# A change to a kernel

A Trainium2 kernel in raw Bass. Each change is traced through the code before it is run; then its result is given, and at the end why.

## The inputs

From the reference program:

~~~python
kernel_name = 'mk_seq_preln_d2_jaxref_r8_393f93'
~~~

The reference program's inputs, by name, type and shape:

~~~text
L0_attn_x: float32 [16, 512, 128]
L0_attn_w_dw: float32 [128, 3]
L0_attn_w_pw: float32 [128, 128]
L0_attn_w_qkv: float32 [384, 128]
L0_attn_w_o: float32 [128, 128]
L0_attn_w_gate: float32 [128, 128]
L0_attn_b_gate: float32 [128]
L0_attn_ln_g: float32 [128]
L0_attn_ln_b: float32 [128]
L0_attn_w_moe_gate: float32 [4, 128]
L0_attn_w1: float32 [4, 512, 128]
L0_attn_b1: float32 [4, 512]
L0_attn_w2: float32 [4, 128, 512]
L0_attn_b2: float32 [4, 128]
L0_ffn_gate_w: float32 [8, 128]
L0_ffn_expert_w1: float32 [8, 128, 256]
L0_ffn_expert_w2: float32 [8, 256, 128]
L0_ffn_ln_gamma: float32 [128]
L0_ffn_ln_beta: float32 [128]
L1_attn_Wq: float32 [128, 128]
L1_attn_Wk: float32 [128, 128]
L1_attn_Wv: float32 [128, 128]
L1_ffn_wr: float32 [128, 8]
L1_ffn_br: float32 [8]
L1_ffn_w1: float32 [8, 128, 512]
L1_ffn_b1: float32 [8, 512]
L1_ffn_w2: float32 [8, 512, 128]
L1_ffn_b2: float32 [8, 128]
~~~

## The kernel

This version passes the check below. Parts that the changes do not touch are left out, as marked.

~~~python
from contextlib import ExitStack
import numpy as np
import concourse.bass as bass
from concourse import mybir
F32 = mybir.dt.float32
F32R = mybir.dt.float32r
BF16 = mybir.dt.bfloat16
I32 = mybir.dt.int32
U32 = mybir.dt.uint32
ALU = mybir.AluOpType
ACT = mybir.ActivationFunctionType
AX = mybir.AxisListType
P = 128
BATCHES = 16
SEQ = 512
CT = SEQ // P
TOKENS = BATCHES * SEQ
TILES = TOKENS // P
HEADS, HD = 16, 8
MOE = 4
MOE_CHUNKS = 512 // P
EXPERTS = 8
LN_EPS = 1e-5
ROW = 260
COL_X, COL_TV, COL_ID = 128, 256, 257
SLOT = 256
# ... lines 27 to 41 left out
        at += n
    return at
NW = _columns()
# ... lines 45 to 51 stand in the diff
        at += n
    return at
NCONST = _const_columns()
def program(nc, x, wsmall, consts, w1t, w2t, wr0, wr1, br2, out):
    rows_dram = [nc.dram_tensor(f"rows{i}", (ROWS, ROW), F32, kind="Internal").ap() for i in range(2)]
    mid_dram = nc.dram_tensor("mid", (TOKENS, P), F32, kind="Internal").ap()
    with ExitStack() as ctx:
        def sb(name, shape, dt=F32):
            return ctx.enter_context(nc.sbuf_tensor(name, shape, dt))
# ... lines 61 to 63 left out
        before = sb("before", [P, P], BF16)
# ... lines 65 to 70 left out
        PS = ctx.enter_context(nc.psum_tensor("PS", [P, 8, 512], F32))
        def w(name):
            a, b = WCOLS[name]
            return W[:, a:b]
        def c(name):
            a, b = CCOLS[name]
            return C[:, a:b]
# ... lines 78 to 82 left out
        with ExitStack() as front, ExitStack() as sems:
            H = front.enter_context(nc.sbuf_tensor("H", [P, TOKENS], F32))
# ... lines 85 to 87 left out
            mixture(sems=sems, H=H, LG=LG, w1t=w1t, w2t=w2t, rows=rows_dram[0], scattered=scattered[0], **slots, **shared)
        clear_semaphores(nc)
        with ExitStack() as sems:
            routed(0, sems=sems, rows=rows_dram[0], weights=wr0, b2=None, dest=mid_dram, stored=stored[0], **slots, **shared)
# ... lines 92 to 98 left out
def after_previous(eng, sem, b, per=1):
    if not (isinstance(b, int) and b == 0):
        eng.wait_ge(sem, b * per)
# ... lines 102 to 104 left out
def setup(nc, sems, wsmall, consts, W, C, X, w, c, PS, before, ones, minus_half, eps, scratch):
    with ExitStack() as ctx:
        sem = lambda n: sems.enter_context(nc.semaphore(n))
        weights_in, consts_in, made = sem("weights_in"), sem("consts_in"), sem("made")
        block = ctx.enter_context(nc.Block())
        @block.sync
        def _(sp):
            sp.dma_start(W[:, :], wsmall).then_inc(weights_in, 16)
            sp.dma_start(C[:, :], consts).then_inc(consts_in, 16)
            sp.wait_ge(weights_in, 16)
            sp.wait_ge(consts_in, 16)
        @block.vector
        def _(dve):
# ... lines 118 to 122 left out
            nc.vector.tensor_copy(before[:, :], c("before"))
            dve.wait_ge(weights_in, 16)
            nc.vector.tensor_scalar(w("b_gate"), w("b_gate"), 0.5, None, ALU.mult)
            nc.vector.tensor_scalar(w("o"), w("o"), 0.5, None, ALU.mult).then_inc(made, 1)
def attention_front(nc, sems, X, w, c, PS, before, ones, minus_half, eps, scratch, H, LG, x):
    with ExitStack() as ctx:
        def sb(name, shape, dt=F32):
            return ctx.enter_context(nc.sbuf_tensor(name, shape, dt))
        def sem(name):
            return sems.enter_context(nc.semaphore("a_" + name))
# ... lines 133 to 137 left out
        carrier = sb("carrier", [P, CT])
        x1c = sb("x1c", [P, SEQ])
        xnT = sb("xnT", [P, SEQ + 2])
# ... lines 141 to 157 stand in the diff
        rdT = spread
        attn = sb("attn", [P, SEQ])
        th = sb("th", [P, SEQ])
# ... lines 161 to 167 left out
        minus_one = sb("minus_one", [P, 1])
        x_in = sem("x_in"); zeroed = sem("zeroed"); act_const = sem("act_const")
        ln1 = sem("ln1"); ln1_stats = sem("ln1_stats"); ve1_done = sem("ve1_done"); rstd1_ready = sem("rstd1_ready")
        xn_ready = sem("xn_ready"); xnT_psum = sem("xnT_psum"); xnT_ready = sem("xnT_ready")
        conv = sem("conv"); pw_psum = sem("pw_psum"); x1_ready = sem("x1_ready")
# ... lines 173 to 179 stand in the diff
        state_psum = sem("state_psum"); state_ready = sem("state_ready")
        den_psum = sem("den_psum"); den_step = sem("den_step"); spread_ready = sem("spread_ready"); rdT_psum = sem("rdT_psum"); rdT_ready = sem("rdT_ready")
        num_psum = sem("num_psum"); attn_ready = sem("attn_ready"); gate_psum = sem("gate_psum")
        wo_psum = sem("wo_psum"); th_ready = sem("th_ready"); x2_step = sem("x2_step")
        x2_psum = sem("x2_psum"); ln2 = sem("ln2"); ln2_stats = sem("ln2_stats"); ve2_done = sem("ve2_done")
        rstd2_ready = sem("rstd2_ready"); z_ready = sem("z_ready"); zT_psum = sem("zT_psum"); h_ready = sem("h_ready")
# ... lines 186 to 200 stand in the diff
            with eng.Fori(0, (BATCHES - 4) // 2) as i:
                for u in range(2):
                    b = i * 2 + (2 + u)
                    steps(b, u, b + 2, b + 1, b + (-1))
            steps(BATCHES - 2, 0, None, BATCHES - 1, BATCHES - 3)
            steps(BATCHES - 1, 1, None, None, BATCHES - 2)
            steps(None, 0, None, None, BATCHES - 1)
        @block.sync
        def _(sp):
            def load(b):
# ... lines 211 to 219 stand in the diff
        def _(pool):
            nc.gpsimd.memset(minus_one[:, :], -1.0).then_inc(act_const, 1)
# ... lines 222 to 224 left out
            nc.gpsimd.memset(vm[:, :, :, :, :], 0.0).then_inc(zeroed, 1)
            def inverse_deviation(b, stats_ready, mean_var, sums, done, result, ready):
                pool.wait_ge(stats_ready, b + 1)
# ... lines 228 to 244 stand in the diff
                    pool.wait_ge(x1_ready, f + 1)
                    if c_ is not None:
                        pool.wait_ge(gate_psum, c_ + 1)
                    nc.gpsimd.tensor_tensor(delta[:, 1 - u, 1:], x1T[:, 1 - u, 1:], x1T[:, 1 - u, 0:SEQ - 1],
                                            ALU.subtract).then_inc(delta_ready, 1)
            stages(pool, steps)
        @block.tensor
        def _(pe):
            def turn_xn(b):
                pe.wait_ge(xn_ready, b + 1)
                after_previous(pe, v_ready, b)
                for t in range(CT):
                    mm = nc.tensor.transpose(PS[:, 0, t * P:(t + 1) * P], xn[:, t, :], ident)
                mm.then_inc(xnT_psum, 1)
            def pointwise(b):
                pe.wait_ge(conv, 3 * b + 3)
# ... lines 261 to 274 stand in the diff
                    mm = nc.tensor.matmul(PS[:, 0, t * P:(t + 1) * P], x1T[:, u, t * P:(t + 1) * P],
                                          w("v"), start=True, stop=True)
                mm.then_inc(v_psum, 1)
            def turn_k(b, u):
                pe.wait_ge(phi_ready, 2 * b + 2)
# ... lines 280 to 298 stand in the diff
                    pe.wait_ge(den_step, 2 * b + 1)
                else:
# ... lines 301 to 321 stand in the diff
                for t in range(CT):
                    mm = nc.tensor.matmul(PS[:, 6, P + t * HEADS:P + (t + 1) * HEADS], prod[:, t * P:(t + 1) * P],
                                          c("heads"), start=False, stop=True, skip_group_check=True)
                mm.then_inc(den_psum, 1)
            def turn_spread(b):
                pe.wait_ge(spread_ready, b + 1)
                after_previous(pe, lg_ready, b)
                for t in range(CT):
                    mm = nc.tensor.transpose(PS[:, 7, t * P:(t + 1) * P], spread[:, t * P:(t + 1) * P], ident)
                mm.then_inc(rdT_psum, 1)
            def gate(b, u):
                pe.wait_ge(rdT_ready, b + 1)
                pe.wait_ge(delta_ready, b + 1)
                nc.tensor.matmul(PS[:, 7, :], w("gate"), delta[:, u, :], start=True, stop=True).then_inc(gate_psum, 1)
            def project_out(b):
                pe.wait_ge(attn_ready, b + 1)
                pe.wait_ge(th_ready, b + 1)
                nc.tensor.matmul(PS[:, 7, :], w("o"), attn[:, :], start=True, stop=True).then_inc(wo_psum, 1)
            def turn_x2(b):
                pe.wait_ge(x2_step, 2 * b + 2)
                for t in range(CT):
                    mm = nc.tensor.transpose(PS[:, 7, t * P:(t + 1) * P], x2T[:, t * P:(t + 1) * P], ident)
                mm.then_inc(x2_psum, 1)
            def turn_z(b):
                pe.wait_ge(z_ready, b + 1)
                for t in range(CT):
                    mm = nc.tensor.transpose(PS[:, 7, t * P:(t + 1) * P], z[:, t, :], ident)
                mm.then_inc(zT_psum, 1)
            def logits(b):
                pe.wait_ge(h_ready, b + 1)
                for t in range(CT):
# ... lines 353 to 402 stand in the diff
            nc.scalar.preload_act_table(ACT.Exp)
            act.wait_ge(act_const, 1)
            act.wait_ge(zeroed, 1)
            def copy_xnT(b):
                act.wait_ge(xnT_psum, b + 1)
                after_previous(act, x1_ready, b)
                nc.scalar.activation(xnT[:, 2:], PS[:, 0, :], ACT.Copy).then_inc(xnT_ready, 1)
                act.wait_ge(xnT_ready, b + 1)
# ... lines 411 to 417 stand in the diff
                    src = PS[:, 0, t * P:(t + 1) * P].rearrange("p (g j m) -> p j g m", j=4, m=HD)
                    ins = nc.scalar.activation(diagonal(vm, u, t), src, ACT.Copy)
# ... lines 420 to 433 stand in the diff
                                     ACT.Copy).then_inc(ktok_ready, 1)
            def spread_out(b):
                act.wait_ge(den_step, 2 * b + 2)
                nc.scalar.activation(spread[:, :].rearrange("p (h m) -> p h m", m=HD),
                                     den[:, 1, :].unsqueeze(2).to_broadcast([P, CT * HEADS, HD]),
                                     ACT.Copy).then_inc(spread_ready, 1)
            def copy_rdT(b):
                act.wait_ge(rdT_psum, b + 1)
                nc.scalar.activation(rdT[:, :], PS[:, 7, :], ACT.Copy).then_inc(rdT_ready, 1)
            def gate_tanh(b):
                act.wait_ge(gate_psum, b + 1)
                nc.scalar.activation(th[:, :], PS[:, 7, :], ACT.Tanh, bias=w("b_gate"), scale=0.5).then_inc(th_ready, 1)
            def scale_h(b):
                act.wait_ge(zT_psum, b + 1)
                nc.scalar.activation(H[:, bass.ds(b * SEQ, SEQ)], PS[:, 7, :], ACT.Identity, bias=w("ln_b"), scale=w("ln_g"))
                nc.scalar.activation(h[:, :], PS[:, 7, :], ACT.Identity, bias=w("ln_b"), scale=w("ln_g")).then_inc(h_ready, 1)
            def copy_logits(b):
# ... lines 451 to 474 stand in the diff
            stages(act, steps)
        @block.vector
        def _(dve):
            def stats(b):
# ... lines 479 to 483 left out
                for t in range(CT):
                    ins = nc.vector.bn_aggr(mv[:, t, :], st[:, t, :])
                ins.then_inc(ln1_stats, 1)
            def normalise(b):
                dve.wait_ge(rstd1_ready, b + 1)
                for t in range(CT):
                    xt = X[:, bass.ds(b * CT + t, 1), :].rearrange("p o d -> p (o d)")
                    ins = nc.vector.tensor_scalar(xn[:, t, :], xt, mv[:, t, 0:1], rstd[:, t:t + 1],
                                                  ALU.subtract, ALU.mult)
                ins.then_inc(xn_ready, 1)
            def convolve(b):
                for k in (1, 2):
                    dve.wait_ge(conv, 3 * b + k)
                    nc.vector.scalar_tensor_tensor(y[:, k % 2, :], xnT[:, k:k + SEQ], w("dw")[:, k:k + 1],
# ... lines 498 to 526 stand in the diff
                dve.wait_ge(state_psum, 3 * b + t + 1)
                nc.vector.tensor_tensor(state[:, t, :], PS[:, 6, 0:P], c("block"), ALU.mult).then_inc(state_ready, 1)
            def invert(b):
                dve.wait_ge(den_psum, b + 1)
# ... lines 531 to 543 stand in the diff
                nc.vector.tensor_tensor(attn[:, :], PS[:, 5, :], rdT[:, :], ALU.mult).then_inc(attn_ready, 1)
            def close(b):
                dve.wait_ge(wo_psum, b + 1)
                dve.wait_ge(th_ready, b + 1)
                nc.vector.scalar_tensor_tensor(x2T[:, :], th[:, :], 1.0, PS[:, 7, :], ALU.add, ALU.mult).then_inc(x2_step, 1)
                dve.wait_ge(x2_step, 2 * b + 1)
                dve.wait_ge(x1_copied, b + 1)
                nc.vector.tensor_tensor(x2T[:, :], x2T[:, :], x1c[:, :], ALU.add).then_inc(x2_step, 1)
            def stats2(b):
# ... lines 553 to 556 left out
                for t in range(CT):
                    ins = nc.vector.bn_aggr(mv2[:, t, :], st2[:, t, :])
                ins.then_inc(ln2_stats, 1)
            def residual2(b):
                nc.vector.tensor_tensor(tokens(X, b), tokens(X, b), PS[:, 7, :].rearrange("p (c d) -> p c d", c=CT),
                                        ALU.add)
            def normalise2(b):
                dve.wait_ge(rstd2_ready, b + 1)
                for t in range(CT):
# ... lines 566 to 614 stand in the diff
        def sb(name, shape, dt=F32):
            return ctx.enter_context(nc.sbuf_tensor("m_" + name, shape, dt))
        def sem(name):
            return sems.enter_context(nc.semaphore("m_" + name))
# ... lines 619 to 624 left out
        gate = sb("gate", [P, TILES, MOE])
# ... lines 626 to 637 left out
        parts = sem("parts")
# ... lines 639 to 644 left out
        block = ctx.enter_context(nc.Block())
        ident = c("ident")
        N = MOE * MOE_CHUNKS
        routing = Routing(0, ctx, nc, sems, X, w, c, PS, before, ones, minus_half, eps, scratch, rows, slot_row, slot_expert,
# ... lines 649 to 701 left out
        def _(pe):
# ... lines 703 to 730 left out
            def back(b, e):
# ... lines 732 to 734 left out
                for t in range(CT):
                    mm = nc.tensor.matmul(PS[:, 7, t * P:(t + 1) * P], oe[:, e % 2, t * P:(t + 1) * P], ident,
                                          is_transpose=True, start=(e == 0 and t == 0), stop=(e == MOE - 1),
                                          skip_group_check=True)
# ... lines 739 to 812 left out
        def _(dve):
# ... lines 814 to 836 left out
            def split_rows(b, v):
                rows = H[:, bass.ds(b * SEQ, SEQ)]
# ... lines 839 to 882 left out
class Routing:
    def __init__(self, layer, ctx, nc, sems, X, w, c, PS, before, ones, minus_half, eps, scratch, rows, slot_row, slot_expert,
                 bank, scattered, x_ready):
        self.layer, self.nc, self.X, self.c, self.before, self.ones = layer, nc, X, c, before, ones
        self.minus_half, self.eps, self.scratch, self.rows = minus_half, eps, scratch, rows
# ... lines 888 to 890 left out
        self.bias = w("br1")
        self.bank = PS[:, bank, :]
        def sb(name, shape, dt=F32):
            return ctx.enter_context(nc.sbuf_tensor(f"r{layer}_" + name, shape, dt))
        def sem(name):
            return sems.enter_context(nc.semaphore(f"r{layer}_" + name))
# ... lines 897 to 944 left out
        self.exp_ready = sem("exp_ready")
# ... lines 946 to 982 left out
        scores = self.bank[:, 0:CT * EXPERTS].rearrange("p (t e) -> p t e", t=CT)
# ... lines 984 to 1102 left out
            mm = nc.tensor.transpose(self.bank[:, t * P:(t + 1) * P], self.row[:, u, t, 0:P], self.c("ident"))
# ... lines 1104 to 1143 left out
def routed(layer, nc, sems, X, w, c, PS, before, ones, minus_half, eps, scratch, rows, weights, b2, dest, slot_row, slot_expert, stored):
    chunks = (2, 4)[layer]
    B1 = 2 * chunks * P
    with ExitStack() as ctx:
        def sb(name, shape, dt=F32):
            return ctx.enter_context(nc.sbuf_tensor(f"f{layer}_" + name, shape, dt))
        def sem(name):
            return sems.enter_context(nc.semaphore(f"f{layer}_" + name))
# ... lines 1152 to 1174 left out
        block = ctx.enter_context(nc.Block())
        ident = c("ident")
# ... lines 1177 to 1185 left out
        def since(s, n):
            return not isinstance(s, int) or s >= n
# ... lines 1188 to 1269 left out
        def _(act):
# ... lines 1271 to 1287 left out
            def gate(s, u, turn):
# ... lines 1289 to 1292 left out
                for a in range(2):
                    ins = nc.scalar.activation(y[:, v, a, :], PS[:, 6 + v, a * P:(a + 1) * P], ACT.Copy,
                                               scale=row[:, u, a, COL_TV:COL_TV + 1])
# ... lines 1296 to 1307 left out
        def _(dve):
# ... lines 1309 to 1317 left out
            def statistics(s, u):
# ... lines 1319 to 1327 left out
                for a in range(2):
                    ins = nc.vector.bn_aggr(mv[:, v, a, :], st[:, v, a, :])
                ins.then_inc(mv_ready, 1)
            def close(s, u):
                v = u % 2
                dve.wait_ge(mv_ready, s + 1)
                for a in range(2):
                    ins = nc.vector.scalar_tensor_tensor(centred[:, v, a, :], y[:, v, a, :], mv[:, v, a, 0:1], w("gamma"),
# ... lines 1336 to 1340 left out
                for a in range(2):
                    ins = nc.vector.scalar_tensor_tensor(res[:, u, a, :], centred[:, v, a, :], rstd[:, v, a:a + 1],
# ... lines 1343 to 1355 left out
def softmax_attention(nc, sems, X, w, c, PS, before, ones, minus_half, eps, scratch, mid, rows, slot_row, slot_expert, scattered):
    with ExitStack() as ctx:
        def sb(name, shape, dt=F32):
            return ctx.enter_context(nc.sbuf_tensor("s_" + name, shape, dt))
        def sem(name):
            return sems.enter_context(nc.semaphore("s_" + name))
# ... lines 1362 to 1382 left out
        block = ctx.enter_context(nc.Block())
        ident = c("ident")
# ... lines 1385 to 1399 left out
        def steps(eng, *which):
            return lambda b, u, turn: [lambda step=step: step(eng, b, u, turn) for step in which]
# ... lines 1402 to 1426 left out
        def _(pe):
            nc.tensor.matmul(PS[:, 1, 0:P], w("q1"), w("k1"), start=True, stop=True).then_inc(qk_psum, 1)
            def f(b, u):
# ... lines 1430 to 1435 left out
                def project():
# ... lines 1437 to 1445 left out
            def a(b, u, nxt, sent):
# ... lines 1447 to 1463 left out
                def weigh(t):
# ... lines 1465 to 1497 left out
        def _(act):
# ... lines 1499 to 1510 left out
            def a(b, u, nxt, sent):
                def exps(t):
# ... lines 1513 to 1536 left out
        def _(dve):
            dve.wait_ge(qk_psum, 1)
            nc.vector.tensor_copy(qk[:, :], PS[:, 1, 0:P]).then_inc(qk_ready, 1)
            def f(b, u):
                def stats():
# ... lines 1542 to 1545 left out
                    for t in range(CT):
                        ins = nc.vector.bn_aggr(mv[:, t, :], st[:, t, :])
                    ins.then_inc(ln_stats, 1)
                def normalise():
                    dve.wait_ge(rstd_ready, b + 1)
                    for t in range(CT):
                        xt = X[:, bass.ds(b * CT + t, 1), :].rearrange("p o d -> p (o d)")
                        ins = nc.vector.tensor_scalar(xn[:, t, :], xt, mv[:, t, 0:1], rstd[:, t:t + 1],
                                                      ALU.subtract, ALU.mult)
                    ins.then_inc(xn_ready, 1)
                return [stats, normalise]
            def a(b, u, nxt, sent):
# ... lines 1558 to 1572 left out
                def invert():
                    dve.wait_ge(prob_ready, CT * b + CT)
                    nc.vector.reciprocal(inverse[:, 0, :], total[:, :]).then_inc(inv_step, 1)
                    dve.wait_ge(inv_step, 2 * b + 1)
                    nc.vector.tensor_scalar(inverse[:, 1, :], inverse[:, 0, :], float(P) ** -0.5, None,
                                            ALU.mult).then_inc(inv_step, 1)
                def add_residual():
                    dve.wait_ge(inv_step, 2 * b + 2)
                    dve.wait_ge(out_psum, CT * b + CT)
                    for t in range(CT):
                        xt = X[:, bass.ds(b * CT + t, 1), :].rearrange("p o d -> p (o d)")
                        ins = nc.vector.scalar_tensor_tensor(xt, PS[:, 6, t * P:(t + 1) * P], inverse[:, 1, t:t + 1], xt,
                                                             ALU.mult, ALU.add)
                    ins.then_inc(x_ready, 1)
# ... lines 1587 to 1600 left out
                invert()
                add_residual()
# ... lines 1603 to 1621 stand in the diff
    t["sel"] = sel.reshape(P, -1)
    t["ids"] = p[:, None] + P * np.arange(TILES)[None, :]
    t["iota"] = np.broadcast_to(np.arange(EXPERTS), (P, EXPERTS))
    t["region"] = np.broadcast_to(REGION * np.arange(EXPERTS), (P, EXPERTS))
    t["slots"] = np.broadcast_to(np.arange(NSLOT), (P, NSLOT))
# ... lines 1627 to 1638 stand in the diff
        "router0": i["L0_ffn_gate_w"].T, "q1": i["L1_attn_Wq"], "k1": i["L1_attn_Wk"], "v1": i["L1_attn_Wv"].T,
        "router1": i["L1_ffn_wr"], "br1": rows(i["L1_ffn_br"]),
        "gamma": rows(i["L0_ffn_ln_gamma"]), "beta": rows(i["L0_ffn_ln_beta"]),
    }
    wsmall = np.concatenate([t[n] for n in WCOLS], axis=1)
# ... lines 1644 to 1664 left out
~~~

## The check

Each version is built for the chip and then run in the instruction-level simulator with its race detector on. The run must end, and the outputs must be finite and agree with the reference within bounds. A version can fail by a data race, a semaphore race, a deadlock, NaN or inf, wrong values, a read of memory that it has not written, or a refusal by the build. The simulator fills memory that was never written with NaN and refuses most reads of bytes that still belong to an earlier tile. The race detector takes semaphore waits and drains, with what follows from them, as order. Queue order serves between TensorE's matmuls and transposes, except in the row-tile case below; on another engine it does not order a compute instruction's write after an earlier compute instruction's read, whatever the distance. It also counts as data races, when nothing orders them, two engines on one PSUM bank and 32-partition quadrant, reads included; two matmuls from different row tiles of one tiling mode into one bank and quadrant; and two Pool instructions in which different Q7 cores both read or both write the same 16 partitions, the cores being counted from each operand's start partition. A wait on an engine's compute instruction covers its earlier compute instructions. Most reads of SBUF or PSUM bytes last written under another tensor's name are refused, padding included.

## Change 1, to the kernel above

~~~diff
--- before.py
+++ after.py
@@ -45,7 +45,7 @@
 CCOLS = {}
 def _const_columns():
     at = 0
-    for name, n in [("ident", P), ("cos", SEQ), ("sin", SEQ), ("tri", P), ("block", P), ("group", 4),
+    for name, n in [("ident", P), ("cos", SEQ), ("sin", SEQ), ("tri", P), ("block", P),
                     ("heads", HEADS), ("sel", MOE * P), ("before", P), ("ids", TILES), ("iota", EXPERTS),
                     ("region", EXPERTS), ("slots", NSLOT)]:
         CCOLS[name] = (at, at + n)
@@ -141,17 +141,19 @@
         y = sb("y", [P, 2, SEQ])
         x1T = sb("x1T", [P, 2, SEQ])
         delta = sb("delta", [P, 2, SEQ])
-        rot = sb("rot", [P, 2, SEQ])
-        ex = sb("ex", [P, SEQ])
+        rot = sb("rot", [P, 2, 2, SEQ])
+        ex = sb("ex", [P, 2, SEQ])
         qphi = sb("qphi", [P, 2, SEQ])
         kphi = sb("kphi", [P, 2, SEQ])
         vt = sb("vt", [P, 2, CT, P])
         vm = sb("vm", [P, 2, CT, 4, P])
         ktok = sb("ktok", [P, CT - 1, P])
-        qm = sb("qm", [P, 2, 4, SEQ])
+        parts = sb("parts", [P, 2, 2, SEQ], F32R)
+        kr = sb("kr", [P, 2, 4, SEQ], F32R)
+        qr = sb("qr", [P, 2, 4, SEQ], F32R)
         kp = sb("kp", [P, SEQ])
         prod = sb("prod", [P, SEQ])
-        am = sb("am", [P, 3, 4 * P])
+        am = sb("am", [P, 4, 4 * P])
         state = sb("state", [P, CT - 1, P])
         den = sb("den", [P, 2, CT * HEADS])
         spread = sb("spread", [P, SEQ])
@@ -173,7 +175,8 @@
         delta_ready = sem("delta_ready")
         qk_psum = sem("qk_psum"); qk_read = sem("qk_read"); rot_step = sem("rot_step"); exp_ready = sem("exp_ready")
         phi_ready = sem("phi_ready"); v_psum = sem("v_psum"); v_ready = sem("v_ready")
-        kT_psum = sem("kT_psum"); ktok_ready = sem("ktok_ready"); qm_ready = sem("qm_ready")
+        kT_psum = sem("kT_psum"); ktok_ready = sem("ktok_ready"); hi_ready = sem("hi_ready"); parts_ready = sem("parts_ready")
+        q_stacked = sem("q_stacked"); k_stacked = sem("k_stacked")
         x1_copied = sem("x1_copied"); carried = sem("carried")
         kp_ready = sem("kp_ready"); prod_ready = sem("prod_ready")
         scores_psum = sem("scores_psum"); am_ready = sem("am_ready"); am_used = sem("am_used")
@@ -186,15 +189,17 @@
         lg_psum = sem("lg_psum"); lg_ready = sem("lg_ready")
         block = ctx.enter_context(nc.Block())
         ident = c("ident")
-        SCORE_BANK = [3, 4] * 4 + [1, 2, 3, 4] * 2
+        COPIES = 16 * 3 * 4
         def diagonal(t, u, tile):
             base = t[:, u, tile, 0, 0:1]
             ap = [list(base.ap[0]), [P + HD, 4], [4 * HD, 4], [1, HD]]
             return bass.AP(tensor=base.tensor, offset=base.offset, ap=ap)
         def tokens(t, b):
             return t[:, bass.ds(b * CT, CT), :]
+        def since(b, n):
+            return not isinstance(b, int) or b >= n
         def stages(eng, steps):
-            steps(None, 0, 0, None, None)
+            steps(None, 1, 0, None, None)
             steps(None, 1, 1, 0, None)
             steps(0, 0, 2, 1, None)
             steps(1, 1, 3, 2, 0)
@@ -211,9 +216,21 @@
                 after_previous(sp, x_in, b, 16)
                 src = x[bass.ds(b, 1), :, :].rearrange("o (c p) d -> p (o c) d", p=P)
                 sp.dma_start(X[:, bass.ds(b * CT, CT), :], src).then_inc(x_in, 16)
+            def stack(b, u):
+                for which, (dst, order, signal) in enumerate([(qr, (0, 1, 0), q_stacked), (kr, (0, 0, 1), k_stacked)]):
+                    sp.wait_ge(parts_ready, 2 * b + which + 1)
+                    if since(b, 2):
+                        sp.wait_ge(scores_psum, 16 * (b + (-1)))
+                    for slot, part in enumerate(order):
+                        for j in range(4):
+                            rows = slice(32 * j + HD * slot, 32 * j + HD * slot + HD)
+                            sp.dma_start(dst[rows, u, :, :].bitcast(F32),
+                                         parts[32 * j:32 * j + 32, which, part, :].bitcast(F32)).then_inc(signal, 16)
             def steps(b, u, n, f, c_):
                 if n is not None:
                     load(n)
+                if f is not None:
+                    stack(f, 1 - u)
             stages(sp, steps)
             sp.wait_ge(x_in, 16 * BATCHES)
         @block.gpsimd
@@ -228,17 +245,25 @@
                 nc.gpsimd.tensor_tensor(sums[:, :], mean_var[:, :, 1], eps[:, 0:CT], ALU.add).then_inc(done, 1)
                 pool.wait_ge(done, b + 1)
                 nc.gpsimd.tensor_tensor(result[:, :], sums[:, :], minus_half[:, :], ALU.pow).then_inc(ready, 1)
+            def low_part(b, u, which, full):
+                pool.wait_ge(hi_ready, 2 * b + which + 1)
+                nc.gpsimd.tensor_tensor(parts[:, which, 1, :], full[:, u, :], parts[:, which, 0, :].bitcast(F32),
+                                        ALU.subtract).then_inc(parts_ready, 1)
             def steps(b, u, n, f, c_):
-                if b is not None:
-                    pool.wait_ge(kp_ready, b + 1)
-                    nc.gpsimd.tensor_tensor(prod[:, :], qphi[:, u, :], kp[:, :], ALU.mult).then_inc(prod_ready, 1)
                 if n is not None:
                     inverse_deviation(n, ln1_stats, mv, ve, ve1_done, rstd, rstd1_ready)
+                if f is not None:
+                    low_part(f, 1 - u, 0, qphi)
+                    low_part(f, 1 - u, 1, kphi)
                 if b is not None:
                     after_previous(pool, x2_step, b, 2)
                     after_previous(pool, carried, b)
                     nc.gpsimd.tensor_tensor(carrier[:, :], minus_half[:, :], minus_half[:, :], ALU.mult).then_inc(carried, 1)
                     nc.gpsimd.tensor_copy(x1c[:, :], x1T[:, u, :]).then_inc(x1_copied, 1)
+                if f is not None:
+                    pool.wait_ge(kp_ready, f + 1)
+                    after_previous(pool, den_psum, f)
+                    nc.gpsimd.tensor_tensor(prod[:, :], qphi[:, 1 - u, :], kp[:, :], ALU.mult).then_inc(prod_ready, 1)
                 if c_ is not None:
                     inverse_deviation(c_, ln2_stats, mv2, ve2, ve2_done, rstd2, rstd2_ready)
                 if f is not None:
@@ -261,14 +286,11 @@
                 nc.tensor.matmul(PS[:, 0, :], w("pw"), y[:, 0, :], start=True, stop=True).then_inc(pw_psum, 1)
             def project(b, u, name, n):
                 pe.wait_ge(x1_ready, b + 1)
-                if n:
-                    pe.wait_ge(qk_read, 2 * b + 1)
-                else:
-                    after_previous(pe, qk_read, b, 2)
-                    if not isinstance(b, int) or b >= 2:
-                        pe.wait_ge(am_ready, 16 * (b + (-1)))
-                nc.tensor.matmul(PS[:, 1, :], w(name), x1T[:, u, :], start=True, stop=True)
-                nc.tensor.matmul(PS[:, 2, :], w(name + "s"), x1T[:, u, :],
+                after_previous(pe, qk_read, b, 2)
+                if since(b, 2):
+                    pe.wait_ge(am_ready, 16 * (b + (-1)) - 2 * (1 - n))
+                nc.tensor.matmul(PS[:, 1 + 2 * n, :], w(name), x1T[:, u, :], start=True, stop=True)
+                nc.tensor.matmul(PS[:, 2 + 2 * n, :], w(name + "s"), x1T[:, u, :],
                                  start=True, stop=True).then_inc(qk_psum, 1)
             def values(b, u):
                 for t in range(CT):
@@ -280,19 +302,23 @@
                 for t in range(CT - 1):
                     mm = nc.tensor.transpose(PS[:, 6, (t + 1) * P:(t + 2) * P], kphi[:, u, t * P:(t + 1) * P], ident)
                 mm.then_inc(kT_psum, 1)
-            def scores(b, u, n, f):
-                t, g = divmod(n, 4)
-                if n >= 2 and n not in (8, 9):
-                    pe.wait_ge(am_ready, 16 * b + n - (1 if n < 8 else 3))
-                elif n < 2:
-                    after_previous(pe, am_ready, b, 16)
-                elif f is not None:
-                    pe.wait_ge(qk_read, 2 * f + 2)
-                if n == 0:
-                    pe.wait_ge(qm_ready, b + 1)
-                rows, cols = slice(32 * g, 32 * g + 32), slice(t * P, (t + 1) * P)
-                nc.tensor.matmul(PS[:, SCORE_BANK[n], :].rearrange("p (j q) -> p j q", j=4), kphi[rows, u, cols],
-                                 qm[rows, u, :, cols], start=True, stop=True).then_inc(scores_psum, 1)
+            def scores(b, u, t, f):
+                if t:
+                    pe.wait_ge(am_ready, 16 * b + 4 * t)
+                else:
+                    if f is not None:
+                        pe.wait_ge(qk_read, 2 * f + 2)
+                    else:
+                        after_previous(pe, am_ready, b, 16)
+                    pe.wait_ge(q_stacked, COPIES * (b + 1))
+                    pe.wait_ge(k_stacked, COPIES * (b + 1))
+                for g in range(4):
+                    for j in range(4):
+                        rows, cols = slice(32 * j, 32 * j + 3 * HD), slice(t * P, (t + 1) * P)
+                        mm = nc.tensor.matmul(PS[:, 1 + j, g * P:(g + 1) * P], kr[rows, u, g, cols], qr[rows, u, g, cols],
+                                              start=True, stop=True)
+                        if g == 3:
+                            mm.then_inc(scores_psum, 1)
             def update_state(b, u, t):
                 if t:
                     pe.wait_ge(state_ready, 3 * b + t)
@@ -301,21 +327,21 @@
                     pe.wait_ge(ktok_ready, b + 1)
                 nc.tensor.matmul(PS[:, 6, 0:P], ktok[:, t, :], vt[:, u, t, :], start=(t == 0), stop=True,
                                  skip_group_check=True).then_inc(state_psum, 1)
-            def weigh(b, u, n):
-                t, g = divmod(n, 4)
-                if n == 0:
+            def weigh(b, u, t):
+                if t == 0:
                     after_previous(pe, attn_ready, b)
-                if g == 0 and t:
+                else:
                     pe.wait_ge(state_ready, 3 * b + t)
                     nc.tensor.matmul(PS[:, 5, t * P:(t + 1) * P], state[:, t - 1, :],
                                      qphi[:, u, t * P:(t + 1) * P], start=True, stop=False, skip_group_check=True)
-                pe.wait_ge(am_ready, 16 * b + n + 1)
                 for j in range(4):
-                    mm = nc.tensor.matmul(PS[32 * g:32 * g + 32, 5, t * P:(t + 1) * P],
-                                          vm[:, u, t, j, 32 * g:32 * g + 32],
-                                          am[:, n % 3, j * P:(j + 1) * P],
-                                          start=(t == 0 and j == 0), stop=(j == 3), skip_group_check=True)
-                mm.then_inc(am_used, 1)
+                    pe.wait_ge(am_ready, 16 * b + 4 * t + j + 1)
+                    for g in range(4):
+                        mm = nc.tensor.matmul(PS[32 * g:32 * g + 32, 5, t * P:(t + 1) * P],
+                                              vm[:, u, t, j, 32 * g:32 * g + 32],
+                                              am[:, j, g * P:(g + 1) * P],
+                                              start=(t == 0 and j == 0), stop=(j == 3), skip_group_check=True)
+                    mm.then_inc(am_used, 1)
             def denominators(b):
                 pe.wait_ge(prod_ready, b + 1)
                 pe.wait_ge(state_ready, 3 * b + 1)
@@ -353,50 +379,47 @@
                     mm = nc.tensor.matmul(PS[:, 7, t * MOE:(t + 1) * MOE], h[:, t * P:(t + 1) * P], w("moe_gate"),
                                           start=True, stop=True)
                 mm.then_inc(lg_psum, 1)
-            def steps(b, u, n_, f, c_):
+            def steps(b, u, n, f, c_):
+                if f is not None:
+                    project(f, 1 - u, "q", 0)
+                if c_ is not None:
+                    weigh(c_, 1 - u, 3)
+                if f is not None:
+                    project(f, 1 - u, "k", 1)
                 if b is not None:
                     turn_k(b, u)
-                    pe.wait_ge(v_ready, b + 1)
-                for n in range(16):
-                    if b is not None:
-                        if n < 8:
-                            scores(b, u, n, f)
-                        if 7 <= n < 15:
-                            scores(b, u, n + 1, f)
-                    if c_ is not None:
-                        if n == 0:
-                            gate(c_, 1 - u)
-                        if n == 2:
-                            project_out(c_)
-                        if n == 5:
-                            turn_x2(c_)
-                        if n == 9:
-                            turn_z(c_)
-                        if n == 11:
-                            logits(c_)
-                    if f is not None:
-                        if n == 0:
-                            project(f, 1 - u, "q", 0)
-                        if n == 1:
-                            values(f, 1 - u)
-                        if n == 4:
-                            project(f, 1 - u, "k", 1)
-                    if n_ is not None:
-                        if n == 9:
-                            turn_xn(n_)
-                        if n == 13:
-                            pointwise(n_)
-                    if b is not None:
-                        if n in (1, 5, 9):
-                            update_state(b, u, n // 4)
-                        if n >= 1:
-                            weigh(b, u, n - 1)
-                        if n == 3:
-                            denominators(b)
-                        if n == 12:
-                            turn_spread(b)
+                if c_ is not None:
+                    gate(c_, 1 - u)
                 if b is not None:
-                    weigh(b, u, 15)
+                    scores(b, u, 0, f)
+                if c_ is not None:
+                    project_out(c_)
+                if f is not None:
+                    values(f, 1 - u)
+                if b is not None:
+                    update_state(b, u, 0)
+                    weigh(b, u, 0)
+                    scores(b, u, 1, f)
+                    denominators(b)
+                if c_ is not None:
+                    turn_x2(c_)
+                if n is not None:
+                    turn_xn(n)
+                if b is not None:
+                    update_state(b, u, 1)
+                    weigh(b, u, 1)
+                    scores(b, u, 2, f)
+                if n is not None:
+                    pointwise(n)
+                if b is not None:
+                    update_state(b, u, 2)
+                    weigh(b, u, 2)
+                    scores(b, u, 3, f)
+                if c_ is not None:
+                    turn_z(c_)
+                    logits(c_)
+                if b is not None:
+                    turn_spread(b)
             stages(pe, steps)
         @block.scalar
         def _(act):
@@ -411,7 +434,7 @@
                 nc.scalar.activation(y[:, 0, :], xnT[:, 0:SEQ], ACT.Copy, scale=w("dw")[:, 0:1]).then_inc(conv, 1)
             def copy_v(b, u):
                 act.wait_ge(v_psum, b + 1)
-                if not isinstance(b, int) or b >= 2:
+                if since(b, 2):
                     act.wait_ge(am_used, 16 * (b + (-1)))
                 nc.scalar.activation(vt[:, u, :, :].rearrange("p c d -> p (c d)"), PS[:, 0, :], ACT.Copy)
                 for t in range(CT):
@@ -420,14 +443,11 @@
                 ins.then_inc(v_ready, 1)
             def exps(b, n):
                 act.wait_ge(rot_step, 6 * b + 3 * n + 3)
-                nc.scalar.activation(ex[:, :], rot[:, 0, :], ACT.Exp, bias=minus_one[:, 0:1]).then_inc(exp_ready, 1)
-            def mask_queries(b, u):
-                act.wait_ge(phi_ready, 2 * b + 1)
-                if not isinstance(b, int) or b >= 2:
-                    act.wait_ge(scores_psum, 16 * (b + (-1)))
-                for j in range(4):
-                    ins = nc.scalar.activation(qm[:, u, j, :], qphi[:, u, :], ACT.Copy, scale=c("group")[:, j:j + 1])
-                ins.then_inc(qm_ready, 1)
+                nc.scalar.activation(ex[:, n, :], rot[:, n, 0, :], ACT.Exp, bias=minus_one[:, 0:1]).then_inc(exp_ready, 1)
+            def high_part(b, u, which, full):
+                act.wait_ge(phi_ready, 2 * b + which + 1)
+                after_previous(act, (q_stacked, k_stacked)[which], b, COPIES)
+                nc.scalar.activation(parts[:, which, 0, :], full[:, u, :], ACT.Copy).then_inc(hi_ready, 1)
             def copy_k(b):
                 act.wait_ge(kT_psum, b + 1)
                 nc.scalar.activation(ktok[:, :, :].rearrange("p c d -> p (c d)"), PS[:, 6, P:CT * P],
@@ -451,24 +471,23 @@
                 act.wait_ge(lg_psum, b + 1)
                 nc.scalar.activation(LG[:, bass.ds(b * (CT * MOE), CT * MOE)], PS[:, 7, 0:CT * MOE],
                                      ACT.Copy).then_inc(lg_ready, 1)
-            def steps(b, u, n_, f, c_):
+            def steps(b, u, n, f, c_):
                 if b is not None:
                     copy_k(b)
                 if c_ is not None:
                     gate_tanh(c_)
                 if f is not None:
+                    exps(f, 0)
+                    exps(f, 1)
+                    high_part(f, 1 - u, 0, qphi)
                     copy_v(f, 1 - u)
-                    exps(f, 0)
+                    high_part(f, 1 - u, 1, kphi)
                 if b is not None:
                     spread_out(b)
-                if f is not None:
-                    exps(f, 1)
-                    mask_queries(f, 1 - u)
+                if n is not None:
+                    copy_xnT(n)
                 if c_ is not None:
                     scale_h(c_)
-                if n_ is not None:
-                    copy_xnT(n_)
-                if c_ is not None:
                     copy_logits(c_)
                 if b is not None:
                     copy_rdT(b)
@@ -498,29 +517,27 @@
                                                    y[:, 1 - k % 2, :], ALU.mult, ALU.add).then_inc(conv, 1)
             def residual(b, u):
                 dve.wait_ge(pw_psum, b + 1)
-                if not isinstance(b, int) or b >= 2:
+                if since(b, 2):
                     dve.wait_ge(x1_copied, b + (-1))
                     dve.wait_ge(delta_ready, b + (-1))
                 nc.vector.tensor_tensor(x1T[:, u, :], PS[:, 0, :], xnT[:, 2:], ALU.add).then_inc(x1_ready, 1)
             def rotate(b, n):
-                if n:
-                    dve.wait_ge(phi_ready, 2 * b + 1)
-                else:
-                    after_previous(dve, phi_ready, b, 2)
+                after_previous(dve, phi_ready, b, 2)
                 dve.wait_ge(qk_psum, 2 * b + n + 1)
-                nc.vector.tensor_tensor(rot[:, 0, :], PS[:, 1, :], c("cos"), ALU.mult).then_inc(rot_step, 1)
-                nc.vector.tensor_tensor(rot[:, 1, :], PS[:, 2, :], c("sin"), ALU.mult).then_inc(qk_read, 1)
+                nc.vector.tensor_tensor(rot[:, n, 0, :], PS[:, 1 + 2 * n, :], c("cos"), ALU.mult).then_inc(rot_step, 1)
+                nc.vector.tensor_tensor(rot[:, n, 1, :], PS[:, 2 + 2 * n, :], c("sin"), ALU.mult).then_inc(qk_read, 1)
             def rotated(b, n):
                 dve.wait_ge(rot_step, 6 * b + 3 * n + 1)
                 dve.wait_ge(qk_read, 2 * b + n + 1)
-                nc.vector.scalar_tensor_tensor(rot[:, 0, :], rot[:, 0, :], 1.0, rot[:, 1, :],
+                nc.vector.scalar_tensor_tensor(rot[:, n, 0, :], rot[:, n, 0, :], 1.0, rot[:, n, 1, :],
                                                ALU.add, ALU.add).then_inc(rot_step, 2)
             def phi(b, u, n, dst):
                 dve.wait_ge(exp_ready, 2 * b + n + 1)
-                nc.vector.scalar_tensor_tensor(dst[:, u, :], ex[:, :], 1.0, rot[:, 0, :], ALU.min,
+                nc.vector.scalar_tensor_tensor(dst[:, u, :], ex[:, n, :], 1.0, rot[:, n, 0, :], ALU.min,
                                                ALU.max).then_inc(phi_ready, 1)
             def prefix(b, u):
                 dve.wait_ge(phi_ready, 2 * b + 2)
+                after_previous(dve, prod_ready, b)
                 nc.vector.tensor_tensor_scan(kp[:, :], kphi[:, u, :], kphi[:, u, :], 0.0,
                                              ALU.add, ALU.max).then_inc(kp_ready, 1)
             def mask_state(b, t):
@@ -531,13 +548,16 @@
                 nc.vector.tensor_scalar(den[:, 0, :], PS[:, 6, P:P + CT * HEADS], 1e-6, None, ALU.add).then_inc(den_step, 1)
                 dve.wait_ge(den_step, 2 * b + 1)
                 nc.vector.reciprocal(den[:, 1, :], den[:, 0, :]).then_inc(den_step, 1)
-            def mask_scores(b, n):
-                dve.wait_ge(scores_psum, 16 * b + n + 1)
-                if n >= 3:
-                    dve.wait_ge(am_used, 16 * b + n - 2)
-                nc.vector.tensor_tensor(am[:, n % 3, :].rearrange("p (j q) -> p j q", j=4),
-                                        PS[:, SCORE_BANK[n], :].rearrange("p (j q) -> p j q", j=4),
-                                        c("tri").unsqueeze(1).to_broadcast([P, 4, P]), ALU.mult).then_inc(am_ready, 1)
+            def mask_scores(b, t):
+                for j in range(4):
+                    dve.wait_ge(scores_psum, 16 * b + 4 * t + j + 1)
+                    if t:
+                        dve.wait_ge(am_used, 16 * b + 4 * (t - 1) + j + 1)
+                    else:
+                        after_previous(dve, am_used, b, 16)
+                    nc.vector.tensor_tensor(am[:, j, :].rearrange("p (g q) -> p g q", g=4),
+                                            PS[:, 1 + j, :].rearrange("p (g q) -> p g q", g=4),
+                                            c("tri").unsqueeze(1).to_broadcast([P, 4, P]), ALU.mult).then_inc(am_ready, 1)
             def divide(b):
                 dve.wait_ge(am_used, 16 * b + 16)
                 dve.wait_ge(rdT_ready, b + 1)
@@ -566,49 +586,48 @@
                     ins = nc.vector.tensor_scalar(z[:, t, :], PS[:, 7, t * P:(t + 1) * P], mv2[:, t, 0:1],
                                                   rstd2[:, t:t + 1], ALU.subtract, ALU.mult)
                 ins.then_inc(z_ready, 1)
-            def steps(b, u, n_, f, c_):
+            def steps(b, u, n, f, c_):
+                if n is not None:
+                    stats(n)
+                if f is not None:
+                    rotate(f, 0)
                 if c_ is not None:
                     divide(c_)
+                if f is not None:
+                    rotated(f, 0)
+                    rotate(f, 1)
+                    rotated(f, 1)
+                    phi(f, 1 - u, 0, qphi)
                 if b is not None:
-                    prefix(b, u)
-                for n in range(16):
-                    if b is not None:
-                        if n in (2, 6, 10):
-                            mask_state(b, n // 4)
-                        if n == 4:
-                            invert(b)
-                        mask_scores(b, n)
-                    if f is not None:
-                        if n == 1:
-                            rotate(f, 0)
-                        if n == 2:
-                            rotated(f, 0)
-                        if n == 4:
-                            phi(f, 1 - u, 0, qphi)
-                        if n == 6:
-                            rotate(f, 1)
-                        if n == 6:
-                            rotated(f, 1)
-                        if n == 6:
-                            phi(f, 1 - u, 1, kphi)
-                    if c_ is not None:
-                        if n == 3:
-                            close(c_)
-                        if n == 4:
-                            stats2(c_)
-                        if n == 7:
-                            residual2(c_)
-                        if n == 8:
-                            normalise2(c_)
-                    if n_ is not None:
-                        if n == 0:
-                            stats(n_)
-                        if n == 9:
-                            normalise(n_)
-                        if n == 11:
-                            convolve(n_)
-                        if n == 14:
-                            residual(n_, u)
+                    mask_scores(b, 0)
+                    mask_state(b, 0)
+                if f is not None:
+                    phi(f, 1 - u, 1, kphi)
+                    prefix(f, 1 - u)
+                if c_ is not None:
+                    close(c_)
+                if n is not None:
+                    normalise(n)
+                if b is not None:
+                    invert(b)
+                    mask_scores(b, 1)
+                    mask_state(b, 1)
+                if c_ is not None:
+                    stats2(c_)
+                if n is not None:
+                    convolve(n)
+                if c_ is not None:
+                    residual2(c_)
+                if b is not None:
+                    mask_scores(b, 2)
+                if c_ is not None:
+                    normalise2(c_)
+                if b is not None:
+                    mask_state(b, 2)
+                if n is not None:
+                    residual(n, u)
+                if b is not None:
+                    mask_scores(b, 3)
             stages(dve, steps)
 def mixture(nc, sems, X, w, c, PS, before, ones, minus_half, eps, scratch, H, LG, w1t, w2t, rows, slot_row, slot_expert, scattered):
     with ExitStack() as ctx:
@@ -1603,19 +1622,22 @@
             routing.dve_begin(dve)
             stages(dve, f, a, steps(dve, routing.dve_statistics, routing.dve_normalise, routing.dve_pick, routing.dve_place))
             routing.dve_end(dve)
+def _stacked_rows():
+    p = np.arange(P)
+    return 32 * (p % 4) + HD * (p // 32) + p % 32 // 4
 def _constants():
     t = {}
     p = np.arange(P)
+    nat = _stacked_rows()
     t["ident"] = np.eye(P)
     inv_freq = (np.float32(1.0) / np.power(np.float32(10000.0), np.arange(0, HD, 2, dtype=np.float32) / np.float32(HD))).astype(np.float32)
-    theta = np.arange(SEQ, dtype=np.float32)[None, :] * inv_freq[(p % HD) // 2][:, None]
+    theta = np.arange(SEQ, dtype=np.float32)[None, :] * inv_freq[(nat % HD) // 2][:, None]
     t["cos"] = np.cos(theta)
-    t["sin"] = np.sin(theta) * np.where(p % 2 == 0, -1.0, 1.0)[:, None]
+    t["sin"] = np.sin(theta) * np.where(nat % 2 == 0, -1.0, 1.0)[:, None]
     t["tri"] = p[:, None] <= p[None, :]
     t["before"] = p[:, None] < p[None, :]
-    t["block"] = p[:, None] // HD == p[None, :] // HD
-    t["group"] = (p[:, None] % 32) // HD == np.arange(4)[None, :]
-    t["heads"] = p[:, None] // HD == np.arange(HEADS)[None, :]
+    t["block"] = nat[:, None] // HD == p[None, :] // HD
+    t["heads"] = nat[:, None] // HD == np.arange(HEADS)[None, :]
     sel = np.zeros((P, MOE, P))
     for e in range(MOE):
         sel[[e, e + MOE], e, :] = 1.0
@@ -1627,12 +1649,12 @@
     return np.concatenate([np.asarray(t[n], np.float32) for n in CCOLS], axis=1)
 def _layout(i):
     qkv = i["L0_attn_w_qkv"]
-    swap = np.arange(P) ^ 1
+    nat = _stacked_rows()
     col = lambda a: a.reshape(-1, 1)
     rows = lambda a: np.broadcast_to(a, (P, a.shape[-1]))
     t = {
-        "pw": i["L0_attn_w_pw"].T, "q": qkv[:P].T, "qs": qkv[:P][swap].T, "k": qkv[P:2 * P].T,
-        "ks": qkv[P:2 * P][swap].T, "v": qkv[2 * P:].T, "o": i["L0_attn_w_o"].T, "gate": i["L0_attn_w_gate"].T,
+        "pw": i["L0_attn_w_pw"].T, "q": qkv[:P][nat].T, "qs": qkv[:P][nat ^ 1].T, "k": qkv[P:2 * P][nat].T,
+        "ks": qkv[P:2 * P][nat ^ 1].T, "v": qkv[2 * P:].T, "o": i["L0_attn_w_o"].T, "gate": i["L0_attn_w_gate"].T,
         "moe_gate": i["L0_attn_w_moe_gate"].T, "dw": i["L0_attn_w_dw"], "b_gate": col(i["L0_attn_b_gate"]),
         "ln_g": col(i["L0_attn_ln_g"]), "ln_b": col(i["L0_attn_ln_b"]),
         "b1": i["L0_attn_b1"].reshape(MOE * MOE_CHUNKS, P).T, "b2": i["L0_attn_b2"].T,
~~~

### Trace

1. Hunks in order.
 - Constants: "group" is dropped from CCOLS.
 - Buffers: rot and ex gain an index n. qm goes; F32R parts, kr and qr come. am goes to 4 slots.
 - Semaphores: qm_ready goes; hi_ready, parts_ready, q_stacked and k_stacked come.
 - Helpers: SCORE_BANK goes, COPIES = 192 and `since` come. The first call in `stages` changes from `steps(None, 0, 0, None, None)` to `steps(None, 1, 0, None, None)`.
 - SP: `stack`, 12 DMAs per operand per batch.
 - Pool: `low_part`; prod moves from b to f.
 - PE: project uses banks 1,2 for q and 3,4 for k; scores are per row tile j into bank 1+j; weigh(…,3) moves to the next step; new order; `pe.wait_ge(v_ready, b + 1)` is removed.
 - ACT: `high_part` replaces mask_queries; new order.
 - DVE: n-indexed rot and ex, new mask_scores, prefix moved to f, new order.
 - Host: rows of q and k permuted by `_stacked_rows`.

2. Does the stacking agree with the permutation? A destination of 8 rows x 4 x 512 filled from 32 rows x 512 puts source row 32j+4m+g at row 32j+8*slot+m, index g. `_stacked_rows` gives that row 32g+8j+m, head 4g+j, dim m. vm holds head 4g+j at [j, 32g+8j+m], and weigh pairs it with am[:, j, g*P:]. The orders (0,1,0) and (0,0,1) give hi*hi + lo*hi + hi*lo. The layout agrees.

3. Can a stack semaphore be met by the wrong DMAs? Each operand posts 12*16 = 192 = COPIES per batch. high_part for b waits q_stacked or k_stacked >= 192b, and SP issues b's copies only after parts_ready, which follows that hi_ready. Batches do not overlap on one semaphore.
 For qr/kr reuse at b=2, `sp.wait_ge(scores_psum, 16 * (b + (-1)))` waits 16, which is all of batch 0 (four increments at g == 3, four tiles).

4. Could two row tiles meet in one bank? scores uses rows 32j..32j+24 into bank 1+j, so each bank sees a single row tile. `pe.wait_ge(am_ready, 16 * b + 4 * t)` frees all four banks before tile t. Tile 0 waits qk_read 2f+2, or am_ready 16b when f is None. project q for f=2 waits am_ready 14 (banks 1 and 2 read at t=3), and k waits 16. Both numbers hold.

5. am: mask_scores t=0 waits am_used 16b; t=1, j=2 waits 16b+3, which is weigh(0)'s j=2. weigh waits 16b+4t+j+1. These match. Bank 5 gets start only at t=0, j=0 per quadrant g; the state matmul at t>=1 finds clear bits and overwrites, then the scores add.

6. rot_step: +1, +2, +1, +2 is 6 per batch; the waits 6b+1, 6b+3, 6b+4, 6b+6 fit. rotate waits phi_ready 2b before overwriting rot. phi(f) overwrites batch f-2's qphi after divide(c_) has waited am_used 16c_+16, which includes weigh(c_,3). Pool's and ACT's reads come before through prod_ready/den_psum and parts_ready/q_stacked/scores_psum.

7. The v_ready wait was removed: who orders vt and vm for update_state and weigh? In step b-1, turn_xn(b+1) waits v_ready b+1. For b=15 there is no such n, but update_state(15,0) waits ktok_ready 16, raised by copy_k(15), which comes after copy_v(15) on ACT. A wait on an engine's compute instruction covers its earlier compute instructions, so this closes.

8. Bank 6: turn_k(b) follows weigh(c_,3), whose state_ready 3c_+3 covers the last mask_state. update_state(b,0) waits ktok_ready. prod waits den_psum f before overwriting, and prefix waits prod_ready. These are ordered.

9. Is there a cycle in a middle step, b=4, f=5, c_=3, n=6? PE: project q, weigh(3,3), project k, turn_k, gate(3). ACT: copy_k, gate_tanh, exps, high q. DVE: rotate, divide(3), phi q. Then Pool and SP stack batch 5. scores(4,0) needs stacks of batch 4, issued a step before. Pool's prod(5) waits den_psum 5 = denominators(4), which needs prod_ready 5, from the previous step. No cycle is visible.

10. Now the altered first call. In the loop, a step with u has n = b+2 of the same parity, so `residual(n, u)` writes x1T[:, u] with u = n mod 2: step 0 writes batch 2 to slot 0, step 1 writes batch 3 to slot 1. In the prologue, does n=0 still go to slot 0?
 - First call: `steps(None, 1, 0, None, None)`. u=1, n=0. DVE runs residual(0, 1), whose write is `nc.vector.tensor_tensor(x1T[:, u, :], PS[:, 0, :], xnT[:, 2:], ALU.add)`, so batch 0 goes to x1T[:, 1]. x1_ready becomes 1.
 - Second call: `steps(None, 1, 1, 0, None)`. u=1, n=1, f=0. PE runs `project(f, 1 - u, "q", 0)`, that is project(0, 0), and passes x1_ready >= 1. It reads x1T[:, 0, :] as moving operand.
 - Later in that call residual(1, 1) writes x1T[:, 1] again, losing batch 0.
 - The first write of x1T[:, 0] is residual(2, 0), in the third call.

11. Could something else fill slot 0 first? The printed Pool prologue memsets minus_one and vm; lines 222 to 224 are left out, and nothing printed initialises x1T. Before the change residual(0, 0) was the first writer. Even a zero fill would leave batch 0 computed from zeros. No other use of u runs in the first call: SP only loads, and PE's turn_xn and pointwise take no u.

12. Consequence: project(0), values(0) and Pool's delta for f=0 read x1T[:, 0], never written. The semaphore passes because x1_ready counts batches and not slots. This is met on every schedule, within the second call, before any score exists. No race precedes it: the two writes to slot 1 are both on DVE, with batch 0's pw_psum, qk and conv waits around them.

13. Remaining: F32R operands are written as F32R by ACT and Pool, and copied by bitcast; the Trainium skill does not say whether a build check objects to that form. `c("group")` has no remaining printed user.

14. Weighing: the prologue's wrong slot is certain and early. The forecast is a read of never-written x1T[:, 0, :] by the first projection. NaN in the outputs would be its downstream form, and a build refusal over the new operands is a lesser possibility.

Verdict before the run: it reads memory that it has not written, or goes out of bounds (chance of passing: 3 in 100).

### Result

The version read memory that it had not written, or went out of bounds.

~~~text
RuntimeError: Attempt to read data for sbuf tensor x1T (id: 27) accessed memory that's uninitialized
~~~

## Trying a fix

Step 10 found this fault: the message's "sbuf tensor x1T" is the slot x1T[:, 0] that project(0, 0) reads unwritten, because the first call in `stages` passes u=1 with n=0. Only that argument is wrong, so the repair restores u=0.

~~~diff
--- before.py
+++ after.py
@@ -200,5 +200,5 @@
             return not isinstance(b, int) or b >= n
         def stages(eng, steps):
-            steps(None, 1, 0, None, None)
+            steps(None, 0, 0, None, None)
             steps(None, 1, 1, 0, None)
             steps(0, 0, 2, 1, None)
~~~

With u=0 the first call writes batch 0 to x1T[:, 0], the slot read by project(0, 0), values and delta; batch 1 then takes slot 1. Only `residual(n, u)` uses u in that call, so no wait count or space total changes. The risk is a second fault hidden behind the early stop, in the stacked DMAs, F32R scores or PSUM sharing. The printed waits close when recounted, so a pass is likely. Chance of passing: 88 in 100.

The patched version passed the check.

The pass confirms that batch 0 must land in slot 0 and that no second fault was hidden behind the early stop under this check; the patched version was not run on a chip. The patch cures the fault: the data now goes where the next call reads it, with no wait added. It gives up no overlap, and of the change only the edited prologue argument.

## Why change 1 failed

The deciding rule stands in the message and in the check: memory that was never written may not be read as an operand of a plain matmul, as `project(0, 0)` does here. Before the change, u = 0 in the first call of `stages` protected these lines, since `residual(n, u)` and `project(f, 1 - u, "q", 0)` then met in one slot.

A chip would be harmed too (not run): the projection would take whatever SBUF held, and `residual(1, 1)` overwrites batch 0's only copy.

The trace in hindsight. The forecast was right. Step 10 decided it, by running the two prologue calls with their slots; step 12 added that `x1_ready` counts batches, not slots. These numbers hold on recount: 12 copies of 16 give 192, `scores_psum` 16 per batch, the `am_ready` waits 14 and 16 for batch 2, and `rot_step` 6 per batch.

Step 11 touched left-out lines 222 to 224; the message settles that slot 0 was not fully written before the read. Step 13 left open whether the build objects to the F32R operands and bitcast copies. The failing run reached the simulator and the patched version keeps those lines and passes, so the build accepts them. The pass also agrees with step 9's finding of no cycle.

Step 5 has a false clause: the state matmul in `weigh` is printed with `start=True, stop=False`, so bank 5 gets a start at every t >= 1 too, and that matmul does not rest on bits already clear. Its start clears the bank's bits but not its data. The columns of earlier tiles are finished by then, and the score matmuls of tile t still add onto the state product, so step 5's conclusion stands.

To carry over. When a change edits the slot argument of a prologue call in a two-slot pipeline, run the first calls by hand and compare the slot written for each batch with the slot the next call reads as `1 - u`. A semaphore that counts batches does not show which slot was filled.
